# A change to a kernel

A Trainium2 kernel in raw Bass for eight cores. Each change is traced through the code before it is run; then its result is given, and at the end why.

## The inputs

From the reference program:

~~~python
kernel_name = 'mk_seq_preln_d1_jaxref_1024_9df861'
~~~

The reference program's inputs, by name, type and shape, before any split over the cores:

~~~text
L0_attn_x: float32 [4, 4096, 1024]
L0_attn_W_qkv: float32 [3072, 1024]
L0_attn_conv_w: float32 [3072, 1, 4]
L0_attn_W_z: float32 [1024, 1024]
L0_attn_W_b: float32 [16, 1024]
L0_attn_W_a: float32 [16, 1024]
L0_attn_dt_bias: float32 [16]
L0_attn_A_log: float32 [16]
L0_attn_W_out: float32 [1024, 1024]
L0_ffn_G1_R: float32 [1, 32, 4, 32]
L0_ffn_G2_R: float32 [4, 16, 1, 16]
L0_ffn_G1_I: float32 [1, 32, 4, 32]
L0_ffn_G2_I: float32 [4, 16, 1, 16]
L0_ffn_bias_real: float32 [512]
L0_ffn_bias_imag: float32 [512]
~~~

## The kernel

This version passes the check below. Parts that the changes do not touch are left out, as marked.

~~~python
import numpy as np
import contextlib
import concourse.bass as bass
import concourse.mybir as mybir
F32 = mybir.dt.float32
BF16 = mybir.dt.bfloat16
AF = mybir.ActivationFunctionType
ALU = mybir.AluOpType
H, HD, D, CDIM = 16, 64, 1024, 3072
TT = 512
SPLIT = 5
MASKNEG = -57344.0
NW, NB, NK, NR = 6, 6, 3, 4
def host_prep(inputs):
    f = lambda k: np.asarray(inputs[k], np.float32)
# ... lines 16 to 20 left out
    wall = np.concatenate([W_qkv, W_z], 0)
    wcat = np.ascontiguousarray(
        wall.reshape(32, 128, 8, 128).transpose(0, 3, 2, 1).reshape(32, 128, 1024))
    wout = np.ascontiguousarray(
        W_out.T.reshape(8, 128, 1024).transpose(1, 0, 2).reshape(128, 8192))
    wab = np.ascontiguousarray(
        np.concatenate([W_a, W_b], 0).reshape(32, 8, 128).transpose(2, 1, 0).reshape(128, 256))
    cw = np.ascontiguousarray(
        conv_w[:, 0, :].reshape(24, 128, 4).transpose(1, 0, 2).reshape(128, 96))
    p = np.arange(128)
    r = p % 32
    isa = (r < 16).astype(np.float32)
    hh = r % 16
    prow = np.zeros((128, 2), np.float32)
    prow[:, 0] = np.where(isa > 0, dtb[hh], 0.0)
    prow[:, 1] = np.where(isa > 0, alog[hh], 0.0)
    sel = np.zeros((128, 128), np.float32)
    mask32 = np.zeros((128, 32), np.float32)
    for q in range(128):
        if r[q] < 16:
            par = r[q] % 2
            sel[q, par * 64:(par + 1) * 64] = 1.0
            mask32[q, (q // 32) * 8 + r[q] // 2] = 1.0
    bones32 = np.zeros((128, 8, 32), np.float32)
    for cc in range(8):
        for par in range(2):
            bones32[par * 64:(par + 1) * 64, cc, 2 * cc + par] = 1.0
    bones = np.kron(np.eye(2, dtype=np.float32), np.ones((64, 64), np.float32))
    stc = np.zeros((73, 512), np.float32)
    stc[0:3] = 1.0
    stc[9:] = np.tile(np.repeat(np.eye(64, dtype=np.float32), 2, axis=1), (1, 4))
    mvc = np.zeros((73, 2, 512), np.float32)
    mvc[3:6, 0] = -1.0
# ... lines 54 to 65 stand in the diff
        bones=bones, bonesq=bones * 0.004096,
        bones32=bones32.reshape(128, 256),
# ... lines 68 to 75 stand in the diff
    for core in range(8):
        b, half = core // 2, core % 2
        m = dict(common)
        m["x"] = np.ascontiguousarray(x[b])
        m["half"] = np.array([[half]], np.int32)
        in_maps.append(m)
    return in_maps
K_, V_, Q_, Z_ = 8, 16, 0, 24
class Plan:
    def __init__(self, npre, nown):
        self.npre, self.nown = npre, nown
        self.nt = npre + nown
        self.uses = []
# ... lines 89 to 93 left out
        self.wpos = {k: i for i, k in enumerate(self.uses)}
        self.dpos = {k: i for i, k in enumerate(self.duses)}
        self.wfirst, self.wload, self.wkept, self.wscr = [], [], [], {}
        n32, n16, nst = [0] * NW, [0] * NW, [0] * NW
        for i, (u, cc) in enumerate(self.uses):
# ... lines 99 to 117 left out
        for i, (u, cc) in enumerate(self.duses):
# ... lines 119 to 125 left out
        self.bank = {}
# ... lines 127 to 142 left out
def build_program():
    nc = bass.Bass("TRN2", target_bir_lowering=False)
    es = contextlib.ExitStack()
    def din(name, shape):
        return nc.dram_tensor(name, list(shape), F32, kind="ExternalInput").ap()
    def dint(name, shape, dt):
        return nc.dram_tensor(name, list(shape), dt, kind="Internal").ap()
    d_x = din("x", [8 * TT, D])
    d_half = nc.dram_tensor("half", [1, 1], mybir.dt.int32, kind="ExternalInput").ap()
    d_w = din("wcat", [32, 128, 1024])
    d_wout = din("woutd", [128, 8192])
    d_wab = din("wab", [128, 256])
    d_cw = din("cw", [128, 96])
    d_prow = din("prow", [128, 2])
    d_sel = din("sel", [128, 128])
    d_mask32 = din("mask32", [128, 32])
    d_bones = din("bones", [128, 128])
    d_bonesq = din("bonesq", [128, 128])
    d_bones32 = din("bones32", [128, 256])
    d_i128 = din("i128", [128, 128])
# ... lines 163 to 170 stand in the diff
    escr = dint("escr", [SPLIT, 16, 4, 128], BF16)
    sb = lambda name, shape, dt=BF16: es.enter_context(nc.sbuf_tensor(name, shape, dt))[:]
    wout = sb("s_wout", [128, 8, 1024])
    wbig = sb("s_wbig", [128, 8, 1024])
    wr = [sb(f"s_w{i}", [128, 1024]) for i in range(NW)]
    dg = sb("s_diag", [128, 24, 512])
    lnxT = [sb(f"s_lnxT{i}", [128, 8, TT]) for i in range(2)]
    pre = sb("s_pre", [128, NB, 516])
    halo = sb("s_halo", [128, 3, 8, 4])
    lhalo = sb("s_lhalo", [128, 8, 4])
    kp = sb("s_k", [128, 8, TT])
    vp = [sb(f"s_v{i}", [128, TT]) for i in range(2)]
    qp = sb("s_q", [128, NR, TT])
# ... lines 184 to 192 left out
    rr = sb("s_rr", [128, 1024], F32)
# ... lines 194 to 200 left out
    x2 = [sb(f"s_x2{i}", [128, D], F32) for i in range(4)]
# ... lines 202 to 212 left out
    gcol = sb("s_gcol", [128, 1], F32)
    rhs32 = sb("s_rhs32", [128, 32], F32)
    bnA = sb("s_bnA", [128, 2, 16], F32)
    bnB = sb("s_bnB", [128, 4, 16], F32)
    wab = sb("s_wab", [128, 8, 32])
    cw = sb("s_cw", [128, 24, 4], F32)
    prow = sb("s_prow", [128, 4], F32)
    sel = sb("s_sel", [128, 128], F32)
    mask32 = sb("s_mask32", [128, 32], F32)
    bones = sb("s_bones", [128, 128])
    bonesq = sb("s_bonesq", [128, 128])
    bones32 = sb("s_bones32", [128, 8, 32])
    i128f = sb("s_i128f", [128, 128], F32)
# ... lines 226 to 235 stand in the diff
    pA = es.enter_context(nc.psum_tensor("pA", [128, 1024], F32))[:]
    pO = es.enter_context(nc.psum_tensor("pO", [128, 512], F32))[:]
    sems = {}
    def sem(name):
        if name not in sems:
            sems[name] = es.enter_context(nc.semaphore(name))
        return sems[name]
    EPS5, ONE, EPS6, EPS11 = (cst[:, i:i + 1] for i in range(4))
    def xrow(m):
        return d_x[m * 128:(m + 1) * 128, :]
    def xbuf(m):
        return x2[m - 2] if m in (2, 3) else xa[m % 2]
    def chunk(c):
# ... lines 249 to 251 left out
    def tensor_program(p):
        pe = nc.tensor
        NPRE, NOWN, NT = p.npre, p.nown, p.nt
# ... lines 255 to 257 left out
        def ring(key, name, val):
            k = ring_at[0] % 4
            ring_at[0] += 1
            p.bank[key] = k
            if ring_free[k]:
                pe.wait_ge(sem(ring_free[k][0]), ring_free[k][1])
            ring_free[k] = (name, val)
            return pR[k]
# ... lines 266 to 269 left out
        def first_turn(m):
            pe.wait_ge(sem("v_norm"), m + 1)
            if m == 0:
                pe.wait_ge(sem("c_i128b"), 16)
            pb = ring(("first", m), "a_first", m + 1).bitcast(BF16)
            for dc in range(8):
                ins = pe.transpose(out=pb[:, chunk(dc)], in_=lnx[m % 2][:, chunk(dc)], identity=i128b)
            ins.then_inc(sem("pe_first"), 1)
        def proj(u, cc):
            i = p.wpos[(u, cc)]
            pe.wait_ge(sem(p.wload[i][0]), p.wload[i][1])
            if p.own_halo(u, cc):
                if cc == 0:
                    pe.wait_ge(sem("g_lhalo"), 1)
                ps = ring(("halo", cc), "v_ownhalo", cc + 1)
                for dc in range(8):
                    ins = pe.matmul(ps[:, 0:4], wr[i % NW][:, chunk(dc)], lhalo[:, dc, :],
                                    start=(dc == 0), stop=(dc == 7))
                ins.then_inc(sem("pe_ownhalo"), 1)
            if cc >= Z_:
                ps = ring((u, cc), "a_z", 8 * p.o(u) + cc - Z_ + 1)
            else:
                ps = ring((u, cc), *p.evac[(u, cc)])
            for dc in range(8):
                ins = pe.matmul(ps, wr[i % NW][:, chunk(dc)], lnxT[u % 2][:, dc, :],
                                start=(dc == 0), stop=(dc == 7))
            ins.then_inc(sem("pe_proj"), 1)
        def conv(u, cc):
# ... lines 298 to 302 left out
            if i < 8 or u <= NPRE:
                pe.wait_ge(sem("v_diag"), p.diags.index(cc) + 1)
            ps = ring(("conv", u, cc), "a_silu", i + 1)
            for tap in range(4):
                ins = pe.matmul(ps, dg[:, cc, chunk(tap)], pre[:, i % NB, tap:tap + 512],
                                start=(tap == 0), stop=(tap == 3))
            ins.then_inc(sem("pe_conv"), 1)
        def ksum(u, j):
# ... lines 311 to 316 left out
            for c in range(4):
                ins = pe.matmul(pG[32 * c:32 * c + 32, 256:384], bones32[:, j, :],
                                ksq[k % NK][:, chunk(c)], start=(j == 0), stop=(j == 7),
                                tile_position=(0, 32 * c))
            ins.then_inc(sem("pe_ksum"), 1)
        def gates_ab(u):
# ... lines 323 to 329 left out
            for ab in range(2):
                for dc in range(8):
                    for c in range(4):
                        ins = pe.matmul(pG[32 * c:32 * c + 16, 128 * ab:128 * ab + 128],
                                        wab[:, dc, 16 * ab:16 * ab + 16], lnxT[u % 2][:, dc, chunk(c)],
                                        start=(dc == 0), stop=(dc == 7), tile_position=(0, 32 * c))
            ins.then_inc(sem("pe_gab"), 1)
# ... lines 337 to 344 left out
        def decay(u, i):
# ... lines 346 to 350 left out
            for c in range(4):
                ins = pe.matmul(pA[:, c * 256:(c + 1) * 256], st[k % 2][:, chunk(c)], m4[:, c],
                                start=(c % 2 == 0), stop=(c % 2 == 1))
            ins.then_inc(sem("pe_decay"), 1)
        def qk(u, i):
# ... lines 356 to 358 left out
            for c in range(4):
                for par in range(2):
                    rows = slice(par * 64, par * 64 + 64)
                    ins = pe.matmul(pA[:, par * 512 + c * 128:par * 512 + (c + 1) * 128],
                                    kp[rows, i, chunk(c)], qp[rows, k % NR, chunk(c)],
                                    start=True, stop=True, tile_position=(par * 64, 0))
            ins.then_inc(sem("pe_qk"), 1)
        def state(u, i):
# ... lines 367 to 369 left out
            if a > 0:
                if i > 0 and p.own(u) or i == 0 and p.own(u - 1):
                    pe.wait_ge(sem("v_og"), a - 8 * NPRE)
                else:
                    pe.wait_ge(sem("v_chain"), 4 * a)
            for c in range(4):
                for par in range(2):
                    ins = pe.matmul(pO[par * 64:par * 64 + 64, c * 64:(c + 1) * 64],
# ... lines 378 to 380 left out
            ins.then_inc(sem("pe_state"), 1)
        def attend(u, i):
# ... lines 383 to 386 left out
            if u > 0:
                pe.wait_ge(sem("g_s0"), (8 if NPRE else 0) + k - 8 + 1)
# ... lines 389 to 394 left out
            for c in range(4):
                for par in range(2):
                    rows = slice(par * 64, par * 64 + 64)
                    s_in = S_0[rows, i, :] if c == 0 else Sb[k % 2][rows, c - 1, :]
                    ins = pe.matmul(pO[rows, chunk(c)], s_in, eb[rows, i, chunk(c)],
                                    start=False, stop=(c == 3),
                                    tile_position=(par * 64, par * 64))
            ins.then_inc(sem("pe_attend"), 1)
        def sums(u, k):
# ... lines 404 to 410 left out
            for e in range(2):
                pe.matmul(pA[:, e * 512:(e + 1) * 512], bones, osq[e], start=True, stop=False)
                ins = pe.matmul(pA[:, e * 512:(e + 1) * 512], bonesq, qsq[:, e, :],
                                start=False, stop=True)
            ins.then_inc(sem("pe_ss"), 1)
        def out_part(u, c, hf, ps, a, b):
            for cc in range(a, b):
                if c == 0 and hf == 0 and cc % 2 == 0:
                    pe.wait_ge(sem("v_gated"), 4 * p.o(u) + cc // 2 + 1)
                ins = pe.matmul(ps, og[:, cc, chunk(c)], wout[:, cc, hf * 512:(hf + 1) * 512],
                                start=(cc == 0), stop=(cc == 7))
            if b == 8:
                ins.then_inc(sem("pe_out"), 1)
        def out_bank(u, c, hf):
            if p.o(u) == 0 and c == 0 and hf == 0:
                pe.wait_ge(sem("c_wout"), 16)
            return ring(("out", u, c, hf), "v_x2", 8 * p.o(u) + 2 * c + hf + 1)
# ... lines 428 to 438 stand in the diff
                    ins = pe.matmul(ps, ln2T[n % 2][:, dk, :], wbig[:, dk, hf * 512:(hf + 1) * 512],
                                    start=(dk == 0), stop=(dk == 7))
                ins.then_inc(sem("pe_ffn"), 1)
        for m in range(4):
            first_turn(m)
        for u in range(NT):
# ... lines 445 to 466 stand in the diff
                state(late, 6)
                qk(late, 7)
# ... lines 469 to 489 stand in the diff
            ksum(u, 5)
            if late is not None:
                sums(late, 3)
            if not p.own(u):
                proj(u, V_)
                ksum(u, 6)
                proj(u, V_ + 1)
                ksum(u, 7)
                conv(u, V_)
                proj(u, V_ + 2)
                conv(u, V_ + 1)
                gates_turn(u)
# ... lines 502 to 558 left out
        for c, hf, ps in parts:
            out_part(u, c, hf, ps, 0, 4)
# ... lines 561 to 564 left out
        for c, hf, ps in parts:
            out_part(u, c, hf, ps, 4, 6)
# ... lines 567 to 569 left out
        for c, hf, ps in parts:
            out_part(u, c, hf, ps, 6, 8)
# ... lines 572 to 577 left out
    def scalar_program(p):
        act = nc.scalar
        NPRE, NOWN, NT = p.npre, p.nown, p.nt
# ... lines 581 to 603 left out
        def first_copy(m):
            act.wait_ge(sem("pe_first"), m + 1)
            act.copy(out=lnxT[0][:, :, chunk(m)],
                     in_=pR[p.bank[("first", m)]].bitcast(BF16).rearrange("p (a b) -> p a b", a=8)
                     ).then_inc(sem("a_first"), 1)
        def pre_copy(u, cc):
# ... lines 610 to 616 left out
            act.copy(out=pre[:, i % NB, 3:515], in_=pR[p.bank[(u, cc)]]).then_inc(sem("a_pre"), 1)
        def silu_k(u, j):
# ... lines 619 to 625 left out
            act.activation(out=kp[:, j, :], in_=pR[p.bank[("conv", u, K_ + j)]],
# ... lines 627 to 631 left out
        def silu_v(u, j):
# ... lines 633 to 636 left out
            act.activation(out=vp[a % 2], in_=pR[p.bank[("conv", u, V_ + j)]],
                           func=AF.Silu).then_inc(sem("a_silu"), 1)
        def silu_q(u, j):
            i, k = p.dpos[(u, Q_ + j)], 8 * p.o(u) + j
            act.wait_ge(sem("pe_conv"), i + 1)
            if k >= NR:
                act.wait_ge(sem("pe_qk"), k - NR + 1)
                act.wait_ge(sem("v_qt"), (k - NR) // 2 + 1)
                act.wait_ge(sem("a_qsq"), (k - NR) // 2 + 1)
            act.activation(out=qp[:, k % NR, :], in_=pR[p.bank[("conv", u, Q_ + j)]],
                           func=AF.Silu).then_inc(sem("a_silu"), 1)
        def silu_z(u, j):
            k = 8 * p.o(u) + j
            act.wait_ge(sem("pe_proj"), p.wpos[(u, Z_ + j)] + 1)
            if k >= NR:
# ... lines 652 to 657 stand in the diff
                act.wait_ge(sem("c_prow"), 16)
            else:
                act.wait_ge(sem("pe_gturn"), u)
            act.activation(out=gx[:, 0:128], in_=pG[:, 0:128], func=AF.Exp, bias=prow[:, 0:1])
            act.activation(out=gx[:, 128:256], in_=pG[:, 128:256], func=AF.Exp,
                           scale=-1.0).then_inc(sem("a_gab"), 1)
            act.wait_ge(sem("a_gab"), u + 1)
            act.activation(out=gx, in_=gx, func=AF.Ln, bias=ONE).then_inc(sem("a_gln"), 1)
        def gates_last(u):
            act.wait_ge(sem("v_cum"), u + 1)
            if u > 0:
                act.wait_ge(sem("v_rhs"), u)
            act.activation(out=gcol, in_=gA[:, 127:128], func=AF.Exp).then_inc(sem("a_gcol"), 1)
# ... lines 671 to 693 left out
            act.wait_ge(sem("pe_attend"), k + 1)
            if k >= 2:
                act.wait_ge(sem("pe_ss"), k // 2)
            act.activation(out=osq[k % 2], in_=pO, func=AF.Square).then_inc(sem("a_osq"), 1)
        def q_squares(u, k):
            g = 4 * p.o(u) + k
            s = 2 * g % NR
            act.wait_ge(sem("a_silu"), p.silu(u, Q_ + 2 * k + 1))
            if g > 0:
                act.wait_ge(sem("pe_ss"), g)
            act.activation(out=qsq, in_=qp[:, s:s + 2, :], func=AF.Square).then_inc(sem("a_qsq"), 1)
        def norms(u, k):
            g = 4 * p.o(u) + k
# ... lines 707 to 712 stand in the diff
            act.activation(out=rr, in_=rr, func=AF.Exp, scale=-0.5).then_inc(sem("a_r"), 1)
        act.wait_ge(sem("v_init"), 1)
        ln1_rstd(0)
        ln1_rstd(1)
        ln1_rstd(2)
        first_copy(0)
        ln1_rstd(3)
        first_copy(1)
        first_copy(2)
        first_copy(3)
        act.wait_ge(sem("c_prow"), 16)
        act.activation(out=prow[:, 3:4], in_=prow[:, 1:2], func=AF.Exp).then_inc(sem("a_coef"), 1)
        for u in range(NT):
            late = u - 1 if p.own(u - 1) else None
            m = 4 * (u + 1)
            gates_ab(u)
            if late is not None:
                norms(late, 2)
                decay(late, 6)
# ... lines 732 to 751 stand in the diff
                norms(late, 3)
            if not p.own(u):
                ln1_rstd(m)
                pre_copy(u, V_ + 1)
                gates_k(u)
                silu_v(u, 0)
                silu_v(u, 1)
                pre_copy(u, V_ + 3)
                silu_v(u, 2)
                silu_v(u, 3)
                pre_copy(u, V_ + 5)
                silu_v(u, 4)
                ln1_rstd(m + 2)
# ... lines 765 to 794 left out
                silu_q(u, b)
                if k > 0:
                    square(u, b - 2)
        u = NT - 1
        norms(u, 2)
        decay(u, 6)
        decay(u, 7)
        q_squares(u, 3)
        square(u, 6)
        square(u, 7)
        norms(u, 3)
        for c in range(4):
            ln2_rstd1(u, c)
# ... lines 808 to 814 stand in the diff
                return
            bn = bnA[:, m % 2, :]
            dve.wait_ge(sem(p.xsem(m)[0]), p.xsem(m)[1])
            if m >= 2:
                dve.wait_ge(sem("v_norm"), m - 1)
            dve.bn_stats(out=bn[:, 0:6], in_=xbuf(m)[:, 0:512])
            dve.bn_stats(out=bn[:, 6:12], in_=xbuf(m)[:, 512:1024]).then_inc(sem("v_stat"), 1)
            dve.wait_ge(sem("v_stat"), 2 * m + 1)
            dve.bn_aggr(out=bn[:, 12:14], in_=bn[:, 0:12]).then_inc(sem("v_stat"), 1)
        def ln1_norm(m):
            if m >= 4 * NT:
                return
            bn = bnA[:, m % 2, :]
# ... lines 828 to 830 left out
            dve.tensor_scalar(out=lnx[m % 2], in0=xbuf(m), scalar1=bn[:, 12:13],
                              scalar2=bn[:, 15:16], op0=ALU.subtract,
                              op1=ALU.mult).then_inc(sem("v_norm"), 1)
        def diag(n):
            while built[0] < min(n, len(p.diags)):
                cc = p.diags[built[0]]
                if built[0] == 0:
                    dve.wait_ge(sem("c_i128f"), 16)
                    dve.wait_ge(sem("c_cw"), 16)
                dve.tensor_tensor(out=dg[:, cc, :].rearrange("p (a b) -> p a b", a=4),
                                  in0=i128f[:, None, :].broadcast_to([128, 4, 128]),
                                  in1=cw[:, cc, :, None].broadcast_to([128, 4, 128]),
                                  op=ALU.mult).then_inc(sem("v_diag"), 1)
                built[0] += 1
# ... lines 845 to 874 left out
            dve.tensor_copy(out=halo_pair(u, cc),
                            in_=pre[:, s:s + 2, 512:515]).then_inc(sem("v_keephalo"), 1)
        def pre_copy(u, cc):
            i = p.dpos[(u, cc)]
            if i >= NB:
                dve.wait_ge(sem("pe_conv"), i - NB + 1)
                dve.wait_ge(sem("v_keephalo"), (i - NB) // 2 + 1)
            dve.wait_ge(sem("pe_proj"), p.wpos[(u, cc)] + 1)
            dve.tensor_copy(out=pre[:, i % NB, 3:515],
                            in_=pR[p.bank[(u, cc)]]).then_inc(sem("v_pre"), 1)
        def own_halo(u, cc):
            if not p.own_halo(u, cc):
                return
# ... lines 888 to 921 stand in the diff
            dve.tensor_tensor(out=tmpA, in0=src, in1=dst[:, 0, :],
                              op=ALU.subtract).then_inc(sem(done), 1)
            dve.wait_ge(sem(done), val + 2)
            dve.tensor_copy(out=dst[:, 1, :], in_=tmpA).then_inc(sem(done), 1)
            dve.wait_ge(sem(done), val + 3)
            dve.tensor_tensor(out=tmpA, in0=tmpA, in1=dst[:, 1, :],
                              op=ALU.subtract).then_inc(sem(done), 1)
            dve.wait_ge(sem(done), val + 4)
            dve.tensor_copy(out=dst[:, 2, :], in_=tmpA).then_inc(sem(done), 1)
        def gates_cum(u):
            dve.wait_ge(sem("a_gln"), u + 1)
            if u == 0:
                dve.wait_ge(sem("v_coef"), 1)
            dve.tensor_scalar(out=gx[:, 0:128], in0=gx[:, 0:128], scalar1=prow[:, 2:3],
                              scalar2=None, op0=ALU.mult).then_inc(sem("v_g"), 1)
# ... lines 937 to 940 left out
            dve.tensor_tensor_scan(out=gA[:, 0:128], data0=ONE.broadcast_to([128, 128]),
                                   data1=gx[:, 0:128], initial=0.0, op0=ALU.mult,
                                   op1=ALU.add).then_inc(sem("v_cum"), 1)
# ... lines 944 to 948 left out
            dve.tensor_scalar(out=rhs32, in0=mask32, scalar1=gcol, scalar2=None,
                              op0=ALU.mult).then_inc(sem("v_rhs"), 1)
# ... lines 951 to 957 left out
        def gates_k(u):
            dve.wait_ge(sem("a_gk"), u + 1)
            dve.wait_ge(sem("v_cum"), u + 1)
            dve.scalar_tensor_tensor(out=gx[:, 0:128], in0=gx[:, 0:128], scalar=0.5, op0=ALU.mult,
                                     in1=gx[:, 128:256], op1=ALU.add).then_inc(sem("v_lnk"), 1)
# ... lines 963 to 965 left out
            dve.tensor_tensor(out=gA[:, 128:256], in0=gA[:, 0:128], in1=gx[:, 0:128],
                              op=ALU.add).then_inc(sem("v_at"), 1)
# ... lines 968 to 981 left out
        def kscale(u, i):
# ... lines 983 to 987 left out
            dve.tensor_tensor(out=k4, in0=k4, in1=e3.broadcast_to([128, 4, 2, 64]),
                              op=ALU.mult).then_inc(sem("v_kt"), 1)
        def qtil(u, k):
# ... lines 991 to 995 left out
            dve.tensor_tensor(out=eb[:, 2 * k:2 * k + 2, :], in0=qp[:, s:s + 2, :],
                              in1=eb[:, 2 * k:2 * k + 2, :], op=ALU.mult).then_inc(sem("v_qt"), 1)
        def scores(u, i):
# ... lines 999 to 1001 left out
            dve.tensor_tensor(out=dsb[k % 2], in0=pA, in1=dsb[k % 2],
                              op=ALU.mult).then_inc(sem("v_p"), 1)
        def chain(u, i):
# ... lines 1005 to 1007 left out
            if a >= 8 and k >= 0:
                dve.wait_ge(sem("g_s0"), (8 if NPRE else 0) + k - 7)
# ... lines 1010 to 1013 left out
            for c in range(4):
                if c > 0:
                    dve.wait_ge(sem("v_chain"), 4 * a + c)
                dve.scalar_tensor_tensor(
# ... lines 1018 to 1020 left out
                    in1=pO[:, c * 64:(c + 1) * 64], op0=ALU.mult,
                    op1=ALU.add).then_inc(sem("v_chain"), 1)
# ... lines 1023 to 1027 left out
        def gate_z(u, i):
# ... lines 1029 to 1034 left out
            dve.tensor_tensor(out=og[:, i, :], in0=pO, in1=zp[k % NR],
                              op=ALU.mult).then_inc(sem("v_og"), 1)
        def gate_norm(u, k):
# ... lines 1038 to 1041 left out
            dve.tensor_tensor(out=o2, in0=o2, in1=rr.rearrange("p (a b) -> p a b", a=2),
                              op=ALU.mult).then_inc(sem("v_gated"), 1)
        def add_out(u, c):
# ... lines 1045 to 1049 left out
            for hf in range(2):
                half = x2[c][:, hf * 512:(hf + 1) * 512]
                dve.wait_ge(sem("pe_out"), 2 * n + hf + 1)
                dve.tensor_tensor(out=half, in0=pR[p.bank[("out", u, c, hf)]], in1=half,
                                  op=ALU.add).then_inc(sem("v_x2"), 1)
                dve.wait_ge(sem("v_x2"), 2 * n + hf + 1)
                ins = dve.bn_stats(out=bn[:, 6 * hf:6 * hf + 6], in_=half)
            ins.then_inc(sem("v_stat2"), 1)
            dve.wait_ge(sem("v_stat2"), 2 * n + 1)
            dve.bn_aggr(out=bn[:, 12:14], in_=bn[:, 0:12]).then_inc(sem("v_stat2"), 1)
        def ln2_norm(u, c, alone=False):
# ... lines 1061 to 1065 left out
            dve.tensor_scalar(out=ln2[n % 2], in0=x2[c], scalar1=bn[:, 12:13],
                              scalar2=bn[:, 15:16], op0=ALU.subtract,
                              op1=ALU.mult).then_inc(sem("v_norm2"), 1)
        def add_bias(u, c):
# ... lines 1070 to 1073 left out
            dve.tensor_tensor(out=x2[c], in0=x2[c], in1=biasb, op=ALU.add).then_inc(sem("v_bias"), 1)
        def add_ffn(u, c):
            n = 4 * p.o(u) + c
            dve.wait_ge(sem("v_bias"), n + 1)
            for hf in range(2):
                half = x2[c][:, hf * 512:(hf + 1) * 512]
                dve.wait_ge(sem("pe_ffn"), 2 * n + hf + 1)
                dve.tensor_tensor(out=half, in0=pR[p.bank[("ffn", u, c, hf)]], in1=half,
                                  op=ALU.add).then_inc(sem("v_y"), 1)
        for val, col in ((1e-5, 0), (1.0, 1), (1e-6, 2), (6.4e-11, 3)):
            dve.memset(cst[:, col:col + 1], val)
        dve.memset(pG, 0.0)
        dve.memset(S_f, 0.0)
        dve.memset(S_0, 0.0)
        dve.memset(halo, 0.0).then_inc(sem("v_init"), 1)
        ln1_stats(0)
        ln1_stats(1)
        ln1_norm(0)
        ln1_stats(2)
        ln1_norm(1)
# ... lines 1094 to 1104 stand in the diff
            def kpair(j):
                pre_copy(u, K_ + j)
# ... lines 1107 to 1112 stand in the diff
                chain(u - 1, 5)
            if late is not None:
                gate_norm(late, 2)
                kscale(late, 6)
                kscale(late, 7)
# ... lines 1118 to 1146 stand in the diff
            ln1_stats(m)
            ln1_stats(m + 1)
            halo_out(u, K_ + 6)
            if not p.own(u):
                halo_in(u, V_)
                pre_copy(u, V_)
                ln1_norm(m)
                ln1_norm(m + 1)
                diag(12)
                halo_in(u, V_ + 2)
                gates_k(u)
                pre_copy(u, V_ + 2)
                halo_out(u, V_)
                diag(14)
# ... lines 1161 to 1169 left out
                kscale(u, 2)
                kscale(u, 3)
                diag(16)
                halo_in(u, V_ + 6)
                chain(u, 1)
                pre_copy(u, V_ + 6)
                halo_out(u, V_ + 4)
                kscale(u, 4)
                chain(u, 2)
                ln1_norm(m + 2)
                ln1_norm(m + 3)
                kscale(u, 5)
                chain(u, 3)
# ... lines 1183 to 1189 stand in the diff
                halo_in(u, V_ + a)
                pre_copy(u, V_ + a)
                own_halo(u, Q_ + a)
                diag(16 + 2 * k + 2 if NPRE else 8 + 4 * k + 5)
                if k == 0:
                    gates_k(u)
                    if late is not None:
                        gate_norm(late, 3)
                if k >= 2:
                    gate_norm(u, k - 2)
                if k > 0:
                    kscale(u, a - 2)
                    kscale(u, b - 2)
                    qtil(u, k - 1)
                if k in (1, 2):
                    ln1_norm(m + 2 * k - 2)
                    ln1_norm(m + 2 * k - 1)
                    if late is not None:
# ... lines 1208 to 1214 stand in the diff
                if k > 0:
                    scores(u, a - 2)
                if k == 0 and late is not None:
                    add_out(late, 0)
                pre_copy(u, V_ + b)
                own_halo(u, Q_ + b)
                diag(16 + 2 * k + 3 if NPRE else 8 + 4 * k + 6)
# ... lines 1222 to 1228 stand in the diff
                if k > 0:
                    gate_z(u, a - 2)
                if k == 0 and late is not None:
# ... lines 1232 to 1238 stand in the diff
                if k == 0 and late is not None:
                    add_out(late, 3)
                if k == 1:
                    ln1_stats(m + 2)
                    ln1_stats(m + 3)
                if k >= 2 and late is not None:
                    add_ffn(late, 2 * k - 3)
                if k in (1, 2) and late is not None:
                    add_bias(late, 2 * k - 2)
                    add_bias(late, 2 * k - 1)
        u = NT - 1
        kscale(u, 6)
        kscale(u, 7)
# ... lines 1252 to 1276 left out
    def gpsimd_program(p):
        pool = nc.gpsimd
        NPRE, NOWN, NT = p.npre, p.nown, p.nt
        def const(name, out, in_):
            pool.dma_start(out=out, in_=in_).then_inc(sem(name), 16)
# ... lines 1282 to 1300 left out
        def eb_load(u, h):
# ... lines 1302 to 1306 left out
            for par in range(2):
                src = escr[o].rearrange("h c t -> h (c t)")[8 * h + par:8 * h + 8:2, :]
                pool.dma_start(out=eb[par * 64:(par + 1) * 64, 4 * h:4 * h + 4, :],
                               in_=src[None, :, :].broadcast_to([64, 4, TT])
# ... lines 1311 to 1340 left out
        def state_copy(u, i):
            if u == NT - 1 or u < NPRE - 1:
# ... lines 1343 to 1348 left out
        const("c_wab", wab.rearrange("p a b -> p (a b)"), d_wab)
        w_load(-1, 0)
        const("c_bones32", bones32.rearrange("p a b -> p (a b)"), d_bones32)
        zero_reg = pool.to_reg(0.0)
        pool.wait_ge(sem("v_init"), 1)
        pool.wait_ge(sem("x2"), 16)
        for i in range(1, NW):
            w_load(-1, i)
        const("c_bones", bones, d_bones)
        const("c_bonesq", bonesq, d_bonesq)
        for u in range(NT):
            late = u - 1 if p.own(u - 1) else None
            w_load(u, K_)
            if u == 0:
                for e in range(2):
                    const(f"c_st{e}", st[e], d_stc)
                    const(f"c_mv{e}", mv[e], d_mvc)
            if u == NPRE and NPRE:
# ... lines 1367 to 1395 left out
            if u == max(NPRE - 1, 0):
                const("c_bias", biasb, d_bias.broadcast_to([128, 1024]))
            if not p.own(u):
# ... lines 1399 to 1402 left out
                if u == NPRE - 1:
                    const("c_wout", wout.rearrange("p a b -> p (a b)"), d_wout)
# ... lines 1405 to 1425 left out
            if u == 0 and NPRE == 0:
                const("c_wout", wout.rearrange("p a b -> p (a b)"), d_wout)
# ... lines 1428 to 1430 left out
    def sync_program(p):
        sp = nc.sync
        NPRE, NOWN, NT = p.npre, p.nown, p.nt
        def const(name, out, in_):
            sp.dma_start(out=out, in_=in_).then_inc(sem(name), 16)
        def x_load(m):
            if m >= 4 * NT:
                return
            if m >= 4:
                sp.wait_ge(sem("v_norm"), (m - 4 if m in (4, 5) else m - 2) + 1)
            sp.dma_start(out=xbuf(m), in_=xrow(m)).then_inc(sem(p.xsem(m)[0]), 16)
        def weights(u, cc):
# ... lines 1443 to 1449 left out
            sp.wait_ge(sem("pe_proj"), i - NW + 1)
            if p.wkept[i]:
                sp.wait_ge(sem(f"wkeep{sl}"), p.wkept[i])
            sp.wait_ge(sem(p.wscr[nxt][0]), p.wscr[nxt][1])
            sp.dma_start(out=wr[sl], in_=wscr[nxt]).then_inc(sem(f"wload{sl}"), 16)
        def w_keep(i):
            sp.wait_ge(sem(p.wload[i][0]), p.wload[i][1])
            sp.dma_start(out=wscr[p.uses[i][1]], in_=wr[i % NW]).then_inc(sem(f"wkeep{i % NW}"), 16)
        def x_turn(m):
# ... lines 1459 to 1461 left out
            sp.wait_ge(sem("v_norm"), m + 1)
            if u >= 2:
                sp.wait_ge(sem("pe_proj"), p.projected(u - 2))
            if NPRE and u == NPRE + 1:
                sp.wait_ge(sem("g_lhalo"), 1)
            sp.dma_start_transpose(out=lnxT[u % 2][:, :, chunk(c)],
                                   in_=lnx[m % 2]).then_inc(sem(f"xturn{m % 2}"), 16)
            x_load(m + 2)
        def k_turn(u, i):
            a = 8 * u + i
            sp.wait_ge(sem("a_silu"), p.silu(u, K_ + i))
            if a >= NR:
                sp.wait_ge(sem("pe_state"), a - NR + 1)
            sp.dma_start_transpose(out=kt[a % NR], in_=kp[:, i, :]).then_inc(sem(f"kturn{a % NR}"), 16)
        def v_turn(u, i):
            a = 8 * u + i
            sp.wait_ge(sem("a_silu"), p.silu(u, V_ + i))
            if a >= NR:
                k = a - NR - 8 * NPRE
                if k >= 0:
                    sp.wait_ge(sem("pe_attend"), k + 1)
                else:
                    sp.wait_ge(sem("pe_state"), a - NR + 1)
            sp.dma_start_transpose(out=vt[a % NR], in_=vp[a % 2]).then_inc(sem(f"vturn{a % NR}"), 16)
        def xr_load(u, c):
# ... lines 1487 to 1494 stand in the diff
            sp.wait_ge(sem("v_norm2"), n + 1)
            if n >= 2:
                sp.wait_ge(sem("pe_ffn"), 2 * n - 2)
            sp.dma_start_transpose(out=ln2T[n % 2], in_=ln2[n % 2]).then_inc(sem(f"x2turn{n % 2}"), 16)
        def y_store(u, c):
            n = 4 * p.o(u) + c
            sp.wait_ge(sem("v_y"), 2 * n + 2)
            sp.dma_start(out=y[n * 128:(n + 1) * 128, :], in_=x2[c]).then_inc(sem(f"yout{c}"), 16)
        x_load(1)
        const("c_i128f", i128f, d_i128)
        const("c_cw", cw.rearrange("p a b -> p (a b)"), d_cw)
        x_load(2)
        const("c_prow", prow[:, 0:2], d_prow)
        x_load(3)
        const("c_sel", sel, d_sel)
        const("c_mask32", mask32, d_mask32)
        w_keep(0)
# ... lines 1512 to 1521 stand in the diff
            weights(u, K_)
            if u > 0 and late is None:
                k_turn(u - 1, 7)
                v_turn(u - 1, 7)
            weights(u, K_ + 1)
            for j in range(2, 8):
                weights(u, K_ + j)
                if late is not None and j >= 4:
                    xr_load(late, j - 4)
            if not p.own(u):
                k_turn(u, 0)
                k_turn(u, 1)
# ... lines 1534 to 1584 left out
        for name, val in p.kept_all:
            if val:
                sp.wait_ge(sem(name), val)
        for c in range(4):
            sp.wait_ge(sem(f"yout{c}"), 16 * NOWN)
# ... lines 1590 to 1607 left out
def kernel(**inputs):
# ... lines 1609 to 1611 left out
    out = np.empty((4, 4096, 1024), np.float32)
    cut = SPLIT * TT
    for core in range(8):
# ... lines 1615 to 1620 left out
~~~

## The check

Each version is built for the chip and then run in the instruction-level simulator with its race detector on. The run must end, and the outputs must be finite and agree with the reference within bounds. A version can fail by a data race, a semaphore race, a deadlock, NaN or inf, wrong values, a read of memory that it has not written, or a refusal by the build. The simulator fills memory that was never written with NaN and refuses most reads of bytes that still belong to an earlier tile. The race detector takes semaphore waits and drains, with what follows from them, as order. Queue order serves between TensorE's matmuls and transposes, except in the row-tile case below; on another engine it does not order a compute instruction's write after an earlier compute instruction's read, whatever the distance. It also counts as data races, when nothing orders them, two engines on one PSUM bank and 32-partition quadrant, reads included; two matmuls from different row tiles of one tiling mode into one bank and quadrant; and two Pool instructions in which different Q7 cores both read or both write the same 16 partitions, the cores being counted from each operand's start partition. A wait on an engine's compute instruction covers its earlier compute instructions. Most reads of SBUF or PSUM bytes last written under another tensor's name are refused, padding included.

## Change 1, to the kernel above

~~~diff
--- before.py
+++ after.py
@@ -54,12 +54,16 @@
     mvc[6:9, 1] = -1.0
     mvc[9:] = np.tile(np.where(np.arange(128)[None, :] < 2 * np.arange(64)[:, None],
                                np.float32(MASKNEG), np.float32(0.0)), (1, 4))[:, None, :]
-    def t1(G1):
-        g = np.transpose(G1[0], (2, 1, 0)).reshape(4, 8, 4, 32)
-        return np.repeat(g, 16, axis=1).transpose(1, 0, 2, 3).reshape(128, 512)
-    def t2(G2):
-        g = np.transpose(G2[:, :, 0, :], (2, 0, 1)).reshape(16, 64)
-        return np.tile(g, (8, 1))
+    def g1cols(R, I):
+        out = np.zeros((2, 4, 8, 2, 4, 2, 32), np.float32)
+        for k, G in enumerate((R, I)):
+            g = np.transpose(G[0], (1, 2, 0)).reshape(4, 4, 8, 32).transpose(0, 2, 1, 3)
+            for h in range(2):
+                out[k, :, :, h, :, h ^ k, :] = g
+        return out.reshape(64, 512)
+    def g2rows(R, I):
+        return np.concatenate([np.repeat(np.transpose(G[:, :, 0, :], (0, 1, 2)).reshape(4, 256), 8, axis=0)
+                               for G in (R, I)], 0)
     common = dict(
         wcat=wcat, woutd=wout, wab=wab, cw=cw, prow=prow,
         sel=sel, mask32=mask32,
@@ -68,8 +72,9 @@
         i128=np.eye(128, dtype=np.float32),
         stc=stc, mvc=mvc.reshape(73, 1024),
         biasri=np.concatenate([br, bi]).reshape(1, 1024),
-        t1r=t1(f("L0_ffn_G1_R")), t2r=t2(f("L0_ffn_G2_R")),
-        t1i=t1(f("L0_ffn_G1_I")), t2i=t2(f("L0_ffn_G2_I")),
+        g1=g1cols(f("L0_ffn_G1_R"), f("L0_ffn_G1_I")),
+        g2=g2rows(f("L0_ffn_G2_R"), f("L0_ffn_G2_I")),
+        gsel=np.tile(np.eye(8, dtype=np.float32), (8, 1)),
     )
     common = {k: np.ascontiguousarray(v, dtype=np.float32) for k, v in common.items()}
     in_maps = []
@@ -163,8 +168,9 @@
     d_stc = din("stc", [73, 512])
     d_mvc = din("mvc", [73, 1024])
     d_bias = din("biasri", [1, 1024])
-    d_t1 = [din("t1r", [128, 512]), din("t1i", [128, 512])]
-    d_t2 = [din("t2r", [128, 64]), din("t2i", [128, 64])]
+    d_g1 = din("g1", [64, 512])
+    d_g2 = din("g2", [64, 256])
+    d_gsel = din("gsel", [64, 8])
     y = nc.dram_tensor("y", [SPLIT * TT, D], F32, kind="ExternalOutput").ap()
     wscr = dint("wscr", [32, 128, 1024], BF16)
     ascr = dint("ascr", [SPLIT, 2, 4, 32, 3, 128], BF16)
@@ -226,10 +232,8 @@
     i128b = sb("s_i128b", [128, 128])
     biasb = sb("s_biasb", [128, 1024])
     cst = sb("s_cst", [128, 4], F32)
-    ft1 = [x2[2][:, 0:512], x2[2][:, 512:1024]]
-    ft2 = [x2[3][:, 0:64], x2[3][:, 64:128]]
-    facc = x2[3][:, 512:1024]
-    ftmp = x2[0][:, 0:512]
+    fg1, fg2, fsel = rr[0:64, 0:512], rr[0:64, 512:768], rr[0:64, 768:776]
+    fl = [x2[i][0:64, :].rearrange("p (e d g) -> p e d g", e=8, d=8) for i in range(2)]
     pRG = es.enter_context(nc.psum_tensor("pRG", [128, 2048], F32))[:]
     pR = [pRG[:, 512 * i:512 * i + 512] for i in range(4)]
     pG = es.enter_context(nc.psum_tensor("pG", [128, 512], F32))[:]
@@ -428,11 +432,18 @@
         def outproj(u, c):
             for hf in range(2):
                 out_part(u, c, hf, out_bank(u, c, hf), 0, 8)
+        def unfold(e):
+            if e == 0:
+                pe.wait_ge(sem("v_factor"), 3)
+            ps = ring(("unfold", e), "v_unfold" if e % 2 == 0 else "a_unfold", e // 2 + 1)
+            pe.matmul(ps, fl[e // 8][:, e % 8].rearrange("p d g -> p (d g)"), fg1,
+                      start=True, stop=True).then_inc(sem("pe_unfold"), 1)
         def ffn(u, c):
             n = 4 * p.o(u) + c
             pe.wait_ge(sem(f"x2turn{n % 2}"), 16 * (n // 2 + 1))
             if n == 0:
-                pe.wait_ge(sem("v_unfold"), 72)
+                pe.wait_ge(sem("v_unfold"), 8)
+                pe.wait_ge(sem("a_unfold"), 8)
             for hf in range(2):
                 ps = ring(("ffn", u, c, hf), "v_y", 2 * n + hf + 1)
                 for dk in range(8):
@@ -445,22 +456,34 @@
             late = u - 1 if p.own(u - 1) else None
             gates_ab(u)
             proj(u, K_)
+            if u == 0:
+                unfold(0)
+                unfold(1)
             if late is not None:
                 sums(late, 2)
                 decay(late, 6)
             proj(u, K_ + 1)
+            if u == 0:
+                unfold(2)
+                unfold(3)
             if late is not None:
                 decay(late, 7)
             elif u > 0:
                 state(u - 1, 5)
             conv(u, K_)
             proj(u, K_ + 2)
+            if u == 0:
+                unfold(4)
+                unfold(5)
             conv(u, K_ + 1)
             if late is not None:
                 qk(late, 6)
             elif u > 0:
                 state(u - 1, 6)
             proj(u, K_ + 3)
+            if u == 0:
+                unfold(6)
+                unfold(7)
             conv(u, K_ + 2)
             ksum(u, 0)
             if late is not None:
@@ -469,21 +492,33 @@
             elif u > 0:
                 state(u - 1, 7)
             proj(u, K_ + 4)
+            if u == 0:
+                unfold(8)
+                unfold(9)
             conv(u, K_ + 3)
             ksum(u, 1)
             if late is not None:
                 attend(late, 6)
             proj(u, K_ + 5)
+            if u == 0:
+                unfold(10)
+                unfold(11)
             conv(u, K_ + 4)
             ksum(u, 2)
             if late is not None:
                 state(late, 7)
             proj(u, K_ + 6)
+            if u == 0:
+                unfold(12)
+                unfold(13)
             conv(u, K_ + 5)
             ksum(u, 3)
             if late is not None:
                 attend(late, 7)
             proj(u, K_ + 7)
+            if u == 0:
+                unfold(14)
+                unfold(15)
             conv(u, K_ + 6)
             ksum(u, 4)
             conv(u, K_ + 7)
@@ -652,6 +687,11 @@
                 act.wait_ge(sem("v_og"), k - NR + 1)
             act.activation(out=zp[k % NR], in_=pR[p.bank[(u, Z_ + j)]],
                            func=AF.Silu).then_inc(sem("a_z"), 1)
+        def unfold(e):
+            act.wait_ge(sem("pe_unfold"), e + 1)
+            act.copy(out=wbig.rearrange("p r (f e) -> p e r f", e=16)[:, e],
+                     in_=pR[p.bank[("unfold", e)]].rearrange("p (r f) -> p r f", r=8)
+                     ).then_inc(sem("a_unfold"), 1)
         def gates_ab(u):
             act.wait_ge(sem("pe_gab"), u + 1)
             if u == 0:
@@ -707,6 +747,8 @@
             act.wait_ge(sem("pe_ss"), g + 1)
             if g > 0:
                 act.wait_ge(sem("v_gated"), g)
+            else:
+                act.wait_ge(sem("pe_unfold"), 16)
             act.activation(out=rr, in_=pA, func=AF.Ln, scale=1.0 / 64,
                            bias=EPS11).then_inc(sem("a_r"), 1)
             act.wait_ge(sem("a_r"), 2 * g + 1)
@@ -732,20 +774,36 @@
                 decay(late, 7)
                 q_squares(late, 3)
             gates_last(u)
+            if u == 0:
+                unfold(1)
             pre_copy(u, K_ + 1)
+            if u == 0:
+                unfold(3)
             silu_k(u, 0)
+            if u == 0:
+                unfold(5)
             silu_k(u, 1)
             pre_copy(u, K_ + 3)
+            if u == 0:
+                unfold(7)
             silu_k(u, 2)
             if late is not None:
                 square(late, 6)
+            if u == 0:
+                unfold(9)
             silu_k(u, 3)
             pre_copy(u, K_ + 5)
+            if u == 0:
+                unfold(11)
             silu_k(u, 4)
+            if u == 0:
+                unfold(13)
             silu_k(u, 5)
             if late is not None:
                 square(late, 7)
             pre_copy(u, K_ + 7)
+            if u == 0:
+                unfold(15)
             silu_k(u, 6)
             silu_k(u, 7)
             if late is not None:
@@ -808,7 +866,6 @@
     def vector_program(p):
         dve = nc.vector
         NPRE, NOWN, NT = p.npre, p.nown, p.nt
-        unfolded = [0]
         built = [0]
         def ln1_stats(m):
             if m >= 4 * NT:
@@ -888,34 +945,24 @@
             dve.wait_ge(sem("pe_ownhalo"), cc + 1)
             dve.tensor_copy(out=pre[:, p.dpos[(u, cc)] % NB, 0:3],
                             in_=pR[p.bank[("halo", cc)]][:, 1:4]).then_inc(sem("v_ownhalo"), 1)
-        def unfold(n):
-            for i in range(unfolded[0], min(72, unfolded[0] + n)):
-                k, rc, r = i // 36, i // 9 % 4, i % 9
-                c = (r + 1) // 2
-                if i == 0:
-                    for name in ("c_t1r", "c_t1i", "c_t2r", "c_t2i"):
-                        dve.wait_ge(sem(name), 16)
-                    dve.wait_ge(sem("v_norm"), 4)
-                else:
-                    dve.wait_ge(sem("v_unfold"), i)
-                if r < 7 and (r == 0 or r % 2 == 1):
-                    ins = dve.tensor_tensor(
-                        out=(facc if c == 0 else ftmp).rearrange("p (b e) -> p b e", b=32),
-                        in0=ft1[k][:, rc * 128 + c * 32:rc * 128 + (c + 1) * 32, None]
-                        .broadcast_to([128, 32, 16]),
-                        in1=ft2[k][:, None, c * 16:(c + 1) * 16].broadcast_to([128, 32, 16]),
-                        op=ALU.mult)
-                elif r < 7:
-                    ins = dve.tensor_tensor(out=facc, in0=facc, in1=ftmp, op=ALU.add)
-                elif r == 7:
-                    ins = dve.tensor_copy(out=wbig[:, rc, 512 * k:512 * k + 512], in_=facc)
-                elif k == 0:
-                    ins = dve.tensor_copy(out=wbig[:, 4 + rc, 512:1024], in_=facc)
-                else:
-                    ins = dve.tensor_scalar(out=wbig[:, 4 + rc, 0:512], in0=facc, scalar1=-1.0,
-                                            scalar2=None, op0=ALU.mult)
-                ins.then_inc(sem("v_unfold"), 1)
-            unfolded[0] += n
+        def factors():
+            for name in ("c_g1", "c_g2", "c_gsel"):
+                dve.wait_ge(sem(name), 16)
+            g4 = fg1.rearrange("p (h r f b) -> p h r f b", h=2, r=4, f=2)[:, 1, :, 0, :]
+            dve.tensor_scalar(out=g4, in0=g4, scalar1=-1.0, scalar2=None,
+                              op0=ALU.mult).then_inc(sem("v_factor"), 1)
+            for i in range(2):
+                dve.tensor_tensor(
+                    out=fl[i],
+                    in0=fg2[:, i * 128:(i + 1) * 128].rearrange("p (e g) -> p e g", e=8)[:, :, None, :]
+                    .broadcast_to([64, 8, 8, 16]),
+                    in1=fsel[:, None, :, None].broadcast_to([64, 8, 8, 16]),
+                    op=ALU.mult).then_inc(sem("v_factor"), 1)
+        def unfold(e):
+            dve.wait_ge(sem("pe_unfold"), e + 1)
+            dve.tensor_copy(out=wbig.rearrange("p r (f e) -> p e r f", e=16)[:, e],
+                            in_=pR[p.bank[("unfold", e)]].rearrange("p (r f) -> p r f", r=8)
+                            ).then_inc(sem("v_unfold"), 1)
         def split3(src, dst, done, val):
             dve.tensor_copy(out=dst[:, 0, :], in_=src).then_inc(sem(done), 1)
             dve.wait_ge(sem(done), val + 1)
@@ -1094,11 +1141,12 @@
         ln1_stats(3)
         ln1_norm(2)
         ln1_norm(3)
+        diag(2)
+        factors()
         diag(3)
         dve.wait_ge(sem("a_coef"), 1)
         dve.tensor_scalar(out=prow[:, 2:3], in0=prow[:, 3:4], scalar1=-1.0, scalar2=None,
                           op0=ALU.mult).then_inc(sem("v_coef"), 1)
-        rate = 7 if NPRE == 0 else 4
         for u in range(NT):
             late = u - 1 if p.own(u - 1) else None
             m = 4 * (u + 1)
@@ -1107,6 +1155,8 @@
                 diag(j + 4)
             halo_in(u, K_)
             kpair(0)
+            if u == 0:
+                unfold(0)
             gates_cum(u)
             if u > 0 and not p.own(u - 1):
                 kscale(u - 1, 7)
@@ -1118,29 +1168,36 @@
                 qtil(late, 3)
             halo_in(u, K_ + 2)
             kpair(2)
+            if u == 0:
+                unfold(2)
+                unfold(4)
             halo_out(u, K_)
             if late is not None:
                 scores(late, 6)
             elif u > 0:
                 chain(u - 1, 6)
             halo_in(u, K_ + 4)
-            unfold(rate)
             if late is not None:
                 chain(late, 6)
                 scores(late, 7)
             elif u > 0:
                 chain(u - 1, 7)
             kpair(4)
+            if u == 0:
+                unfold(6)
+                unfold(8)
             halo_out(u, K_ + 2)
-            unfold(rate)
             if late is not None:
                 gate_z(late, 6)
             halo_in(u, K_ + 6)
             if late is not None:
                 chain(late, 7)
             kpair(6)
+            if u == 0:
+                unfold(10)
+                unfold(12)
+                unfold(14)
             halo_out(u, K_ + 4)
-            unfold(rate)
             if late is not None:
                 gate_z(late, 7)
             diag(10)
@@ -1183,7 +1240,6 @@
                 kscale(u, 6)
                 chain(u, 4)
                 halo_out(u, V_ + 6)
-                unfold(rate)
                 continue
             for k in range(4):
                 a, b = 2 * k, 2 * k + 1
@@ -1208,7 +1264,6 @@
                         ln2_norm(late, 2 * k - 2)
                         ln2_norm(late, 2 * k - 1)
                 halo_out(u, V_ + a)
-                unfold(rate)
                 halo_in(u, V_ + b)
                 if k == 0:
                     gates_out(u)
@@ -1222,7 +1277,6 @@
                 if k > 0:
                     chain(u, a - 2)
                     scores(u, b - 2)
-                unfold(rate)
                 if k == 0 and late is not None:
                     add_out(late, 1)
                 halo_out(u, V_ + b)
@@ -1232,7 +1286,6 @@
                     add_out(late, 2)
                 if k >= 2 and late is not None:
                     add_ffn(late, 2 * k - 4)
-                unfold(rate)
                 if k > 0:
                     chain(u, b - 2)
                     gate_z(u, b - 2)
@@ -1487,8 +1540,10 @@
             o = p.o(u)
             if o > 0:
                 sp.wait_ge(sem(f"yout{c}"), 16 * o)
+            elif c < 2:
+                sp.wait_ge(sem("pe_unfold"), 16)
             else:
-                sp.wait_ge(sem("v_unfold"), 72)
+                sp.wait_ge(sem("v_norm"), c + 1)
             sp.dma_start(out=x2[c], in_=xrow(4 * u + c)).then_inc(sem(f"x2load{c}"), 16)
         def x2_turn(u, c):
             n = 4 * p.o(u) + c
@@ -1512,10 +1567,9 @@
         w_keep(1)
         x_load(4)
         x_load(5)
-        const("c_t1r", ft1[0], d_t1[0])
-        const("c_t1i", ft1[1], d_t1[1])
-        const("c_t2r", ft2[0], d_t2[0])
-        const("c_t2i", ft2[1], d_t2[1])
+        const("c_g1", fg1, d_g1)
+        const("c_g2", fg2, d_g2)
+        const("c_gsel", fsel, d_gsel)
         for u in range(NT):
             late = u - 1 if p.own(u - 1) else None
             m = 4 * (u + 1)
~~~

### Trace

1. Hunks in diff order.
- host_prep: `t1`/`t2` give way to `g1cols` [64,512] and `g2rows` [64,256], plus `gsel` [64,8].
- DRAM: inputs `g1`, `g2`, `gsel`.
- SBUF: `fg1`, `fg2`, `fsel` are views of `rr[0:64]` (columns 0:512, 512:768, 768:776). `fl[0]`, `fl[1]` are views of `x2[0][0:64]`, `x2[1][0:64]`.
- PE: `unfold(e)`, e = 0..15, one ring bank each, two after each K projection of u = 0. `ffn` waits `v_unfold` 8 and `a_unfold` 8.
- ACT: `unfold` for odd e copies into `wbig`; the first `norms` waits `pe_unfold` 16.
- DVE: the 72-step `unfold` goes; `factors()` and even-e `unfold` come; the `rate` calls go.
- SP: `xr_load` waits change; the constants are `c_g1`, `c_g2`, `c_gsel`.

2. Shapes of the new matmul. `fl[e // 8][:, e % 8]` is [64, 8, 16] flattened to [64,128]; `fg1` is [64,512]; the output is 512 fp32 columns, one bank. Both operands are F32 from partition 0, and K = 64 matches the rows. `g1cols` has 2*4*8 = 64 rows and 2*4*2*32 = 512 columns. `g2rows` has 4*8 rows twice, 64 by 256. Shapes agree.

3. Output layout. Column e of `wbig.rearrange("p r (f e) -> p e r f", e=16)[:, e]` gives [128, 8, 64], 512 elements, the same as the bank's (r f). Even e is written by DVE and odd e by ACT, so the two engines touch disjoint 2-byte elements. Sixteen values of e cover all 1024 columns of each r. Coverage is complete with 8 increments on each semaphore, matching the `ffn` waits.

4. Ring deadlock? For u = 0 the order is proj0, un0, un1, proj1, un2, un3, conv0, proj2, un4, un5, conv1, and so on, with four banks. conv0 needs un1 evacuated: ACT does that after `gates_last(0)`, which needs `v_cum` from DVE's `gates_cum`, and DVE reaches that after `unfold(0)`; un0 has been issued by then. un4 reuses un2's bank: DVE's `unfold(2)` follows `kpair(2)`, which needs proj2, issued before un4. Middle trip: un8 reuses un6's bank; DVE's `unfold(6)` follows `kpair(4)`, needing proj4, issued before un8. Last: un14 reuses un12's bank, after `kpair(6)`, needing proj6, which PE issues before un12. No cycle in the printed order.

5. `rr` lifetime. The DMAs fill it first; DVE's `factors` waits for all three. The PE reads `fg1` after `v_factor` 3, and the first ACT write of `rr` now waits `pe_unfold` 16. PE completion 16 also follows `v_factor` 3, so DVE's reads of `fg2` and `fsel` are covered too. That lifetime is ordered.

6. The negation writes `g4`, part of `fg1`; the two `fl` products read only `fg2` and `fsel`, so they need no order against it. `v_factor` 3 covers all three for the PE.

7. What was in `x2[0]` and `x2[1]` before? `xbuf(m)` returns `x2[m - 2] if m in (2, 3)`, so `xbuf(2)` is `x2[0]` and `xbuf(3)` is `x2[1]`. `x_load(2)` and `x_load(3)` fill them, and `ln1_norm(2)` and `ln1_norm(3)` read them on DVE with `in0=xbuf(m)`, raising `v_norm` to 3 and 4. `factors` then writes `fl[0]` and `fl[1]` over partitions 0..63, all 1024 columns, of those same tensors. This is a write after a read on one DVE queue. Is there a wait between?

8. The removed block had `dve.wait_ge(sem("v_norm"), 4)` before its first step, when `ftmp` lay in `x2[0]`. `factors` waits only `c_g1`, `c_g2`, `c_gsel`, each 16. What do those imply? SP issues the constants after `x_load(4)` and `x_load(5)`, which wait `v_norm` at m - 4 + 1 = 1 and 2. So the constants prove `v_norm` 2, the reads of `xa[0]` and `xa[1]`, not 3 or 4. `w_keep(0)` and `w_keep(1)` wait on weight loads, which Pool issues after `v_init` and `x2`; those printed waits name no `v_norm`.

9. Other DVE waits between `ln1_norm(3)` and `factors`: `diag(2)` waits `c_i128f` and `c_cw`, DMAs that SP issues right after `x_load(1)`, with no tie to `v_norm`. The `diag` products and the negation merely stand in the queue. `ln1_stats(3)` waits `v_norm` 2, and comes before `ln1_norm(2)`. Lines 828-830, left out, sit before each normalisation and so cannot prove that `ln1_norm(3)` itself has finished.

10. Does queue order close it? The Trainium skill's VectorE page speaks of a DRAIN after each op, but warns it is no data-visibility fence; and the check states that outside TensorE queue order does not order a write after an earlier read, at any distance. The `fl[1]` product against `ln1_norm(3)`'s read of `x2[1]` is therefore unordered. `fl[0]` against `ln1_norm(2)`'s read is likewise uncovered by any printed line.

11. Remaining places. `xr_load` for c < 2 waits `pe_unfold` 16, after the PE's reads of `fl`; through `v_factor` 3 that also covers the DVE reads. For c = 2, 3, `x2[2]` and `x2[3]` have no earlier user now. The 64-row matmuls use ring banks guarded by their evacuations. No second fault appears.

12. Weighing: steps 8 to 10 give a missing order that holds on every schedule, because no semaphore links `v_norm` 4 to the `fl` writes. It is met at the start of the kernel, before any value is compared. The values themselves would probably come out right, but the detector should report the DVE write over `x2` as a data race.

Verdict before the run: it fails with a data race (chance of passing: 6 in 100).

### Result

The version failed with a data race.

~~~text
RaceCondition: Single-core race (core 0)
WRITE(s_x20) without proper synchronization with prior op READ(s_x20) which is DVE instruction #23, but this WRITE is only synchronized with DVE instructions through #22.
Prior Instruction I-7580 : DVE TensorScalarPtr out=[dt.bfloat16@s_lnx0_set:[[1024, 128], [1, 1024]]] in=[dt.float32@s_x20_set:[[1024, 128], [1, 1024]], dt.float32@s_bnA_set+12:[[32, 128], [1, 1]], dt.float32@s_bnA_set+15:[[32, 128], [1, 1]]] op0=AluOpType.subtract reverse0=False op1=AluOpType.mult reverse1=False apply_transpose=False is_tensor_scalar_addr=False is_scalar_tensor_tensor=False is_tensor_tensor_scan=False negate_second_output=False  update:S[v_norm]++1
Current Instruction I-7592 : DVE TensorTensor out=[dt.float32@s_x20_set:[[1024, 64], [1, 1024]]] in=[dt.float32@s_rr_set+512:[[1024, 64], [16, 8], [0, 8], [1, 16]], dt.float32@s_rr_set+768:[[1024, 64], [0, 8], [1, 8], [0, 16]]] op=AluOpType.mult  update:S[v_factor]++1
~~~

## Trying a fix

Steps 7 to 10 found this fault. DVE instruction #23, which updates `v_norm`, is `ln1_norm(2)`'s read of `s_x20`; the flagged write is the `fl[0]` product, ordered only through #22. `fl[1]` has the same gap against `ln1_norm(3)`. A wait for `v_norm` 4 in `factors` covers both.

~~~diff
--- before.py
+++ after.py
@@ -949,4 +949,5 @@
             for name in ("c_g1", "c_g2", "c_gsel"):
                 dve.wait_ge(sem(name), 16)
+            dve.wait_ge(sem("v_norm"), 4)
             g4 = fg1.rearrange("p (h r f b) -> p h r f b", h=2, r=4, f=2)[:, 1, :, 0, :]
             dve.tensor_scalar(out=g4, in0=g4, scalar1=-1.0, scalar2=None,
~~~

The four `ln1_norm` calls stand before `factors` in DVE's queue, so `v_norm` reaches 4 without help from later work and the wait cannot deadlock. It orders both `fl` products after the reads of `x2[0]` and `x2[1]`. The open risks are a fault hidden behind this one: the ring order through left-out lines, two engines writing alternate bf16 columns of `wbig`, or the precision and layout of the new factors. None is visible, so a pass is likely. Chance of passing: 82 in 100.

The patched version passed the check.

The run confirms that a wait for `v_norm` 4 closes the reported pair, and no further fault showed; the patched version was not run on a chip. The patch cures the fault. It keeps the whole change; the negation of `g4`, which touches no `x2` buffer, now waits as well. The wait could also stand just before the loop over `fl`. No run tested `fl[1]` alone.

## Why change 1 failed

The check's own rule decides: off TensorE, queue order does not order a compute instruction's write after an earlier compute instruction's read. Before the change, the removed unfold's `dve.wait_ge(sem("v_norm"), 4)` stood ahead of its first step and covered the reads of both `x2` buffers.

On a chip harm is unlikely (not run): the Trainium skill's PSUM page calls VectorE's queue strict FIFO, and four DVE instructions stand between the pair. Its measured stale cases are reads after writes.

The trace in hindsight. The decisive step is 7, where `xbuf` puts blocks 2 and 3 in the buffers that `fl` overwrites; step 8 found the dropped wait.

One false clause, in step 8: "weight loads, which Pool issues after `v_init` and `x2`". `w_load(-1, 0)` is printed before `pool.wait_ge(sem("v_init"), 1)`; of the first loads, those numbered 1 to 5 follow those waits. The finding stands, since neither wait names `v_norm`.

Step 9 partly leaned on lines 828-830, left out. The message settles that the order stopped short of `ln1_norm(2)`, and that the `fl[0]` pair is met first. Step 10's `fl[1]` pair is not named; it is likely the same fault, and the wait in the patched version covers it too. The pass agrees with steps 2 to 6, whose lines the patched version leaves alone apart from the added wait.

To carry over. When a change drops a block and reuses scratch space, list the waits that went with the block and look up each earlier reader of those buffers through helpers such as `xbuf`; under this detector a compute instruction's write on any engine but TensorE must be ordered, by semaphore waits or drains and what follows from them, after an earlier compute instruction's read of the same bytes on that engine.
